# Neighbour gather moved from per-slot indirect DMA to an on-chip GpSimd indirect copy, with a channel-dealt table, regrouped quantile weights and a split first GIN matmul

A Trainium2 kernel in Tile, reviewed for correctness before it was run.

## The reference

~~~python
import numpy as np
import jax
import jax.numpy as jnp
def _softmax(x, axis=-1):
    return jax.nn.softmax(x, axis=axis)
def _gelu(x):
    return jax.nn.gelu(x, approximate=True)
def _silu(x):
    return jax.nn.silu(x)
def _sigmoid(x):
    return jax.nn.sigmoid(x)
def _layernorm(x, axis=-1, eps=1e-5):
    m = jnp.mean(x, axis=axis, keepdims=True)
    v = jnp.var(x, axis=axis, keepdims=True)
    return (x - m) / jnp.sqrt(v + eps)
def _scatter_add(tgt, idx, src, axis=0):
    return tgt.at[idx].add(src)
def _segment_sum(src, seg, n):
    return jax.ops.segment_sum(src, seg, n)
kernel_name = 'mk_adj_resnorm_d2_adj_64_f97448'
def setup_inputs(seed: int = 0):
    np.random.seed(seed)
    _w = jnp.asarray
    def _rec_inputs():
        import jax
        import jax.numpy as jnp
        _gk = jax.random.key(seed)
        x = -0.003407 + 1.001 * jax.random.normal(jax.random.fold_in(_gk, 1), (16, 1024, 64), jnp.float32)
        _a = jax.random.bernoulli(jax.random.fold_in(_gk, 2), 0.0078125, (16, 1024, 1024))
        _a = jnp.logical_or(_a, jnp.swapaxes(_a, -1, -2))
        _a = jnp.logical_or(_a, jnp.eye(1024, dtype=bool))
        _af = _a.astype(jnp.float32)
        adj = _af
        _nm = jnp.ones((16, 1024), dtype=bool)
        nodemask = _nm
        return x, adj, nodemask
    x, adj, nodemask = _rec_inputs()
    def _L0_gnn_setup():
        import jax, jax.numpy as jnp
        import numpy as np
        TAUS = [0.25, 0.5, 0.75]
        QWEIGHTS = [0.25, 0.5, 0.25]
        T_THRESH = 10
        K_DIL = 2
        EPS_GIN = 0.0
        def _dilate_adj(adj, mask):
            B, N, _ = adj.shape
            eye = jnp.eye(N, dtype=bool)
            adj_ = jnp.where(eye[None], 1.0, adj)
            nb = (adj_ > 0) & (~eye)[None]
            m = nb.sum(-1)
            rank = jnp.cumsum(nb, axis=-1) - 1
            skip = jnp.where(m > T_THRESH, (m + K_DIL - 1) // K_DIL, 1)
            do_dil = (skip > 1) & mask
            removed = nb & do_dil[..., None] & ((rank + 1) % skip[..., None] == 0)
            rem = removed | jnp.swapaxes(removed, 1, 2)
            return jnp.where(rem, 0.0, adj_)
        def _weighted_nanquantile_agg(x, valid):
            B, N, C = x.shape
            big = jnp.finfo(x.dtype).max / 4
            vals = jnp.where(valid[..., None], x[:, None, :, :], big)
            sv = jnp.sort(vals, axis=2)
            m = valid.sum(-1)
            mf = m.astype(x.dtype)
            def gather(idx):
                idxb = jnp.broadcast_to(idx[:, :, None, None], (B, N, 1, C))
                return jnp.take_along_axis(sv, idxb, axis=2)[:, :, 0, :]
            agg = jnp.zeros_like(x)
            for tau, wt in zip(TAUS, QWEIGHTS):
                pos = jnp.clip(tau * (mf - 1.0), 0.0)
                lo = jnp.floor(pos).astype(jnp.int32)
                hi = jnp.ceil(pos).astype(jnp.int32)
                frac = (pos - lo.astype(x.dtype))[..., None]
                q = gather(lo) * (1.0 - frac) + gather(hi) * frac
                agg = agg + wt * q
            return jnp.where((m > 0)[..., None], agg, 0.0)
        key = jax.random.key(seed)
        k0, k1, k2, k3 = jax.random.split(key, 4)
        B, N, C, H, CO = (4, 512, 64, 128, 64)
        x = jax.random.normal(k0, (B, N, C), dtype=jnp.float32)
        u = jax.random.uniform(k1, (B, N, N))
        a = (u < 0.03).astype(jnp.float32)
        adj = jnp.maximum(a, jnp.swapaxes(a, 1, 2))
        mask = jnp.broadcast_to(jnp.arange(N) < N - 32, (B, N))
        W1 = jax.random.normal(k2, (C, H), dtype=jnp.float32) * (1.0 / np.sqrt(C))
        b1 = jnp.zeros((H,), dtype=jnp.float32)
        W2 = jax.random.normal(k3, (H, CO), dtype=jnp.float32) * (1.0 / np.sqrt(H))
        b2 = jnp.zeros((CO,), dtype=jnp.float32)
        return {'x': x, 'adj': adj, 'mask': mask, 'W1': W1, 'b1': b1, 'W2': W2, 'b2': b2}
    _L0_gnn_all = _L0_gnn_setup()
    _L0_gnn_in = {k: v for k, v in _L0_gnn_all.items() if k in ('W1', 'b1', 'W2', 'b2', )}
    del _L0_gnn_all
    def _L1_gnn_setup():
        import jax, jax.numpy as jnp
        import numpy as np
        B, N, H = (4, 512, 64)
        key = jax.random.key(seed)
        ks = jax.random.split(key, 11)
        s = 0.05
        return {'t': jnp.float32(0.5), 'h': jax.random.normal(ks[0], (B, N, H), dtype=jnp.float32), 'adjacency': jax.random.uniform(ks[1], (B, N, N), dtype=jnp.float32), 'W1': jax.random.normal(ks[2], (2 * H, H), dtype=jnp.float32) * s, 'b1': jax.random.normal(ks[3], (H,), dtype=jnp.float32) * s, 'W2': jax.random.normal(ks[4], (H, H), dtype=jnp.float32) * s, 'b2': jax.random.normal(ks[5], (H,), dtype=jnp.float32) * s, 'E1': jax.random.normal(ks[6], (2 * H, H), dtype=jnp.float32) * s, 'be1': jax.random.normal(ks[7], (H,), dtype=jnp.float32) * s, 'E2': jax.random.normal(ks[8], (H, 1), dtype=jnp.float32) * s, 'be2': jax.random.normal(ks[9], (1,), dtype=jnp.float32) * s}
    _L1_gnn_all = _L1_gnn_setup()
    _L1_gnn_in = {k: v for k, v in _L1_gnn_all.items() if k in ('t', 'W1', 'b1', 'W2', 'b2', 'E1', 'be1', 'E2', 'be2', )}
    del _L1_gnn_all
    return {
        "x": x,
        "adj": adj,
        "nodemask": nodemask,
        "L0_gnn_W1": _L0_gnn_in["W1"],
        "L0_gnn_b1": _L0_gnn_in["b1"],
        "L0_gnn_W2": _L0_gnn_in["W2"],
        "L0_gnn_b2": _L0_gnn_in["b2"],
        "L1_gnn_t": _L1_gnn_in["t"],
        "L1_gnn_W1": _L1_gnn_in["W1"],
        "L1_gnn_b1": _L1_gnn_in["b1"],
        "L1_gnn_W2": _L1_gnn_in["W2"],
        "L1_gnn_b2": _L1_gnn_in["b2"],
        "L1_gnn_E1": _L1_gnn_in["E1"],
        "L1_gnn_be1": _L1_gnn_in["be1"],
        "L1_gnn_E2": _L1_gnn_in["E2"],
        "L1_gnn_be2": _L1_gnn_in["be2"],
    }
def reference(x, adj, nodemask, L0_gnn_W1, L0_gnn_b1, L0_gnn_W2, L0_gnn_b2, L1_gnn_t, L1_gnn_W1, L1_gnn_b1, L1_gnn_W2, L1_gnn_b2, L1_gnn_E1, L1_gnn_be1, L1_gnn_E2, L1_gnn_be2):
    import jax
    import jax.numpy as jnp
    def _L0_gnn_ref(x, adj, mask, W1, b1, W2, b2):
        import jax, jax.numpy as jnp
        import numpy as np
        TAUS = [0.25, 0.5, 0.75]
        QWEIGHTS = [0.25, 0.5, 0.25]
        T_THRESH = 10
        K_DIL = 2
        EPS_GIN = 0.0
        def _dilate_adj(adj, mask):
            B, N, _ = adj.shape
            eye = jnp.eye(N, dtype=bool)
            adj_ = jnp.where(eye[None], 1.0, adj)
            nb = (adj_ > 0) & (~eye)[None]
            m = nb.sum(-1)
            rank = jnp.cumsum(nb, axis=-1) - 1
            skip = jnp.where(m > T_THRESH, (m + K_DIL - 1) // K_DIL, 1)
            do_dil = (skip > 1) & mask
            removed = nb & do_dil[..., None] & ((rank + 1) % skip[..., None] == 0)
            rem = removed | jnp.swapaxes(removed, 1, 2)
            return jnp.where(rem, 0.0, adj_)
        def _weighted_nanquantile_agg(x, valid):
            B, N, C = x.shape
            big = jnp.finfo(x.dtype).max / 4
            vals = jnp.where(valid[..., None], x[:, None, :, :], big)
            sv = jnp.sort(vals, axis=2)
            m = valid.sum(-1)
            mf = m.astype(x.dtype)
            def gather(idx):
                idxb = jnp.broadcast_to(idx[:, :, None, None], (B, N, 1, C))
                return jnp.take_along_axis(sv, idxb, axis=2)[:, :, 0, :]
            agg = jnp.zeros_like(x)
            for tau, wt in zip(TAUS, QWEIGHTS):
                pos = jnp.clip(tau * (mf - 1.0), 0.0)
                lo = jnp.floor(pos).astype(jnp.int32)
                hi = jnp.ceil(pos).astype(jnp.int32)
                frac = (pos - lo.astype(x.dtype))[..., None]
                q = gather(lo) * (1.0 - frac) + gather(hi) * frac
                agg = agg + wt * q
            return jnp.where((m > 0)[..., None], agg, 0.0)
        dtp = x.dtype
        adj_d = _dilate_adj(adj, mask)
        agg = _weighted_nanquantile_agg(x, adj_d > 0)
        out = (1.0 + EPS_GIN) * x + agg
        h = jax.nn.relu(jnp.einsum('bnc,ch->bnh', out, W1) + b1)
        y = jnp.einsum('bnh,ho->bno', h, W2) + b2
        return y * mask[..., None].astype(dtp)
    def _L1_gnn_ref(t, h, adjacency, W1, b1, W2, b2, E1, be1, E2, be2):
        import jax, jax.numpy as jnp
        import numpy as np
        B, N, H = (4, 512, 64)
        messages = jnp.einsum('bij,bjh->bih', adjacency, h)
        node_in = jnp.concatenate([h, messages], axis=-1)
        dh = jnp.tanh(node_in @ W1 + b1) @ W2 + b2
        hd = h.shape[-1]
        pi = h @ E1[:hd]
        pj = h @ E1[hd:]
        eh = jnp.tanh(pi[:, :, None, :] + pj[:, None, :, :] + be1)
        edge_updates = (eh @ E2)[..., 0] + be2[0]
        _ = adjacency + edge_updates
        return dh
    x = _layernorm(x + _L0_gnn_ref(x, adj, nodemask, L0_gnn_W1, L0_gnn_b1, L0_gnn_W2, L0_gnn_b2), axis=-1)
    x = _layernorm(x + _L1_gnn_ref(L1_gnn_t, x, adj, L1_gnn_W1, L1_gnn_b1, L1_gnn_W2, L1_gnn_b2, L1_gnn_E1, L1_gnn_be1, L1_gnn_E2, L1_gnn_be2), axis=-1)
    return x
~~~

## The kernel before

This version passed the check below.

~~~python
from contextlib import ExitStack
import concourse.bass as bass
import concourse.tile as tile
from concourse import mybir
from concourse.bass import ds
from concourse.masks import make_identity
from concourse._compat import with_exitstack
F32 = mybir.dt.float32
F16 = mybir.dt.float16
BF16 = mybir.dt.bfloat16
I32 = mybir.dt.int32
U8 = mybir.dt.uint8
AF = mybir.ActivationFunctionType
ALU = mybir.AluOpType
AX = mybir.AxisListType
PSUM = bass.MemoryType.PSUM
P = 128
K = 40
BIG = 8.0e37
OOB = 65536.0
ROUND = 8388608.0
T_THRESH = 10.0
TAUS = ((0.25, 0.25), (0.5, 0.5), (0.75, 0.25))
EPS = 1e-5
@with_exitstack
def kernel_body(
    ctx: ExitStack,
    tc: tile.TileContext,
    x: bass.AP,
    adj: bass.AP,
    nodemask: bass.AP,
    w1a: bass.AP,
    b1a: bass.AP,
    w2a: bass.AP,
    b2a: bass.AP,
    w1b: bass.AP,
    b1b: bass.AP,
    w2b: bass.AP,
    b2b: bass.AP,
    out: bass.AP,
):
    nc = tc.nc
    B, N, C = x.shape
    H = w1a.shape[1]
    NT = N // P
    HALF = N // 2
    HT = NT // 2
    x_rows = x.rearrange("b n c -> (b n) c")
    const = ctx.enter_context(tc.tile_pool(name="const", bufs=1))
    rows = ctx.enter_context(tc.tile_pool(name="rows", bufs=2))
    held = ctx.enter_context(tc.tile_pool(name="held", bufs=NT))
    work = ctx.enter_context(tc.tile_pool(name="work", bufs=2))
    ps_t = ctx.enter_context(tc.tile_pool(name="ps_t", bufs=2, space=PSUM))
    ps_m = ctx.enter_context(tc.tile_pool(name="ps_m", bufs=2, space=PSUM))
    ident = const.tile([P, P], F32, name="ident")
    make_identity(nc, ident)
    ident_h = const.tile([P, P], BF16, name="ident_h")
    nc.vector.tensor_copy(ident_h, ident)
    off_diag = const.tile([P, P], BF16, name="off_diag")
    nc.vector.tensor_scalar(off_diag, ident, -1.0, 1.0, op0=ALU.mult, op1=ALU.add)
    upper = const.tile([P, P], F32, name="upper")
    nc.gpsimd.memset(upper, 1.0)
    nc.gpsimd.affine_select(out=upper, in_=upper, compare_op=ALU.is_ge, fill=0.0, base=0,
                            pattern=[[1, P]], channel_multiplier=-1)
    ones_row = const.tile([P, N], BF16, name="ones_row")
    nc.vector.memset(ones_row, 1.0)
    down = const.tile([P, N], F32, name="down")
    nc.gpsimd.iota(down, pattern=[[-1, N]], base=N, channel_multiplier=0,
                   allow_small_or_imprecise_dtypes=True)
    slot = const.tile([P, K], F32, name="slot")
    nc.gpsimd.iota(slot, pattern=[[1, K]], base=0, channel_multiplier=0,
                   allow_small_or_imprecise_dtypes=True)
    big = const.tile([P, 1], F32, name="big")
    nc.vector.memset(big, BIG)
    eps = const.tile([P, 1], F32, name="eps")
    nc.vector.memset(eps, EPS)
    degree = const.tile([P, B * NT], F32, name="degree")
    def row_of(v, n, name):
        t = const.tile([P, n], F32, name=name)
        nc.sync.dma_start(t, bass.AP(tensor=v.tensor, offset=v.offset, ap=[[0, P], [1, n]]))
        return t
    def column_of(v, n, name):
        t = const.tile([n, 1], F32, name=name)
        nc.sync.dma_start(t, v.rearrange("(n o) -> n o", o=1))
        return t
    def matrix_of(v, name):
        t = const.tile(list(v.shape), F32, name=name)
        nc.sync.dma_start(t, v)
        return t
    w1a_s, w2a_s = matrix_of(w1a, "w1a_s"), matrix_of(w2a, "w2a_s")
    w1b_s, w2b_s = matrix_of(w1b, "w1b_s"), matrix_of(w2b, "w2b_s")
    b1a_c, b1b_c = column_of(b1a, H, "b1a_c"), column_of(b1b, C, "b1b_c")
    b2a_r, b2b_r = row_of(b2a, C, "b2a_r"), row_of(b2b, C, "b2b_r")
    mask = const.tile([P, B * NT], F32, name="mask")
    mask_u8 = const.tile([B * NT, P], U8, name="mask_u8")
    nc.sync.dma_start(mask_u8, nodemask.rearrange("b (t p) -> (b t) p", p=P))
    mask_f = const.tile([B * NT, P], F32, name="mask_f")
    nc.vector.tensor_scalar(mask_f, mask_u8, 0.0, None, op0=ALU.not_equal)
    mask_p = ps_m.tile([P, 512], F32, name="mask_p", tag="m")
    nc.tensor.transpose(mask_p[:, :B * NT], mask_f, ident[:B * NT, :B * NT])
    nc.scalar.copy(mask, mask_p[:, :B * NT])
    def bcast(v, n):
        return v[:, :, None].to_broadcast([v.shape[0], v.shape[1], n])
    def load_x(b):
        t = work.tile([P, NT, C], F32, name="x_s")
        nc.sync.dma_start(t, x[b].rearrange("(t p) c -> p t c", p=P))
        return t
    def dilate(adj_b, mask_b):
        adj_t = work.tile([P, NT, N], F32, name="adj_t", bufs=1)
        kept, removed = [], []
        for t in range(NT):
            blk = slice(t * P, (t + 1) * P)
            a = rows.tile([P, N], F32, name="a", bufs=3)
            nc.sync.dma_start(a, adj_b[blk, :])
            for h in range(2):
                p = ps_t.tile([P, HT, P], F32, name="p_adj", tag="ta")
                for j in range(HT):
                    col = (h * HT + j) * P
                    nc.tensor.transpose(p[:, j, :], a[:, col:col + P], ident)
                nc.scalar.copy(adj_t[:, h * HT:(h + 1) * HT, blk], p)
            nb = rows.tile([P, N], BF16, name="nb")
            nc.vector.tensor_scalar(nb, a, 0.0, None, op0=ALU.is_gt)
            nc.vector.tensor_mul(nb[:, blk], nb[:, blk], off_diag)
            rank = rows.tile([P, N], F16, name="rank", bufs=1)
            nc.vector.tensor_tensor_scan(rank, ones_row, nb, 0.0, op0=ALU.mult, op1=ALU.add)
            s = rows.tile([P, 6], F32, name="s", bufs=3)
            m, skip, do, t1, t2 = (s[:, i:i + 1] for i in range(5))
            nc.vector.tensor_copy(m, rank[:, N - 1:N])
            nc.vector.tensor_scalar(skip, m, 0.5, 0.25, op0=ALU.mult, op1=ALU.add)
            nc.vector.tensor_scalar(skip, skip, ROUND, -ROUND, op0=ALU.add, op1=ALU.add)
            nc.vector.tensor_scalar(do, m, T_THRESH, mask_b[:, t:t + 1], op0=ALU.is_gt, op1=ALU.mult)
            nc.vector.tensor_scalar(t1, skip, 1.0, do, op0=ALU.add, op1=ALU.mult)
            nc.vector.tensor_scalar(t1, t1, -1.0, None, op0=ALU.add)
            nc.vector.tensor_scalar(t2, skip, 2.0, 1.0, op0=ALU.mult, op1=ALU.add)
            nc.vector.tensor_scalar(t2, t2, do, -1.0, op0=ALU.mult, op1=ALU.add)
            hit = rows.tile([P, N], BF16, name="hit", bufs=1)
            nc.vector.tensor_scalar(hit, rank, t1, None, op0=ALU.is_equal)
            nc.vector.scalar_tensor_tensor(hit, rank, t2, hit, op0=ALU.is_equal, op1=ALU.add)
            r = held.tile([P, N], BF16, name="removed")
            nc.vector.tensor_mul(r, hit, nb)
            k = held.tile([P, N], BF16, name="kept")
            nc.vector.tensor_sub(k, nb, r)
            removed.append(r)
            kept.append(k)
        return adj_t, kept, removed
    def neighbours(t, kept, removed, deg):
        blk = slice(t * P, (t + 1) * P)
        p = ps_t.tile([P, N], BF16, name="p_rem", tag="tr")
        for j in range(NT):
            nc.tensor.transpose(p[:, j * P:(j + 1) * P], removed[j][:, blk], ident_h)
        v = rows.tile([P, N], BF16, name="valid")
        nc.vector.scalar_tensor_tensor(v, p, 0.5, kept[t], op0=ALU.is_lt, op1=ALU.mult, accum_out=deg)
        nc.vector.tensor_add(v[:, blk], v[:, blk], ident_h)
        nc.vector.tensor_scalar(deg, deg, 1.0, None, op0=ALU.add)
        return v
    def layer_norm(s, dst):
        st = work.tile([P, 3, NT], F32, name="ln_st")
        nc.vector.tensor_reduce(st[:, 0], s, AX.X, ALU.add)
        nc.vector.tensor_scalar(st[:, 0], st[:, 0], 1.0 / C, None, op0=ALU.mult)
        nc.vector.tensor_sub(s, s, bcast(st[:, 0], C))
        sq = work.tile([P, NT, C], F32, name="ln_sq", bufs=1)
        nc.scalar.activation(sq, s, AF.Square)
        nc.vector.tensor_reduce(st[:, 1], sq, AX.X, ALU.add)
        nc.scalar.activation(st[:, 2], st[:, 1], AF.Sqrt, bias=eps, scale=1.0 / C)
        nc.vector.reciprocal(st[:, 2], st[:, 2])
        nc.vector.tensor_mul(dst, s, bcast(st[:, 2], C))
    def finish(out_b, x_s, mask_b, adj_t, terms):
        p_y = ps_m.tile([P, NT, C], F32, name="p_y", tag="y", bufs=1)
        for h in range(2):
            g_t = work.tile([C, HALF], F32, name="g_t")
            for t in range(HT):
                p = ps_m.tile([P, 512], F32, name="p_g", tag="g", bufs=1)
                todo = terms(h * HT + t)
                for i, term in enumerate(todo):
                    nc.tensor.matmul(p[:C, :P], term, ident, start=(i == 0), stop=(i == len(todo) - 1))
                nc.scalar.copy(g_t[:, t * P:(t + 1) * P], p[:C, :P])
            p = ps_m.tile([P, 512], F32, name="p_h", tag="m")
            nc.tensor.matmul(p[:H, :HALF], w1a_s, g_t, start=True, stop=True)
            h_t = work.tile([H, HALF], F32, name="h_t")
            nc.scalar.activation(h_t, p[:H, :HALF], AF.Relu, bias=b1a_c)
            for t in range(HT):
                nc.tensor.matmul(p_y[:, h * HT + t, :], h_t[:, t * P:(t + 1) * P], w2a_s,
                                 start=True, stop=True)
        y = work.tile([P, NT, C], F32, name="y", bufs=1)
        nc.vector.tensor_add(y, p_y, b2a_r[:, None, :].to_broadcast([P, NT, C]))
        nc.vector.tensor_mul(y, y, bcast(mask_b, C))
        nc.vector.tensor_add(y, y, x_s)
        x1 = work.tile([P, NT, C], F32, name="x1", bufs=1)
        layer_norm(y, x1)
        p_d = ps_m.tile([P, NT, C], F32, name="p_d", tag="y", bufs=1)
        for h in range(2):
            cols = slice(h * HALF, (h + 1) * HALF)
            node_t = work.tile([2 * C, HALF], F32, name="node_t")
            p = ps_m.tile([P, 512], F32, name="p_x", tag="m")
            for t in range(HT):
                nc.tensor.transpose(p[:C, t * P:(t + 1) * P], x1[:, h * HT + t, :], ident)
            nc.scalar.copy(node_t[:C], p[:C, :HALF])
            p = ps_m.tile([P, 512], F32, name="p_msg", tag="m")
            for j in range(NT):
                nc.tensor.matmul(p[C:2 * C, :HALF], x1[:, j, :], adj_t[:, j, cols],
                                 start=(j == 0), stop=(j == NT - 1))
            nc.scalar.copy(node_t[C:], p[C:2 * C, :HALF])
            p = ps_m.tile([P, 512], F32, name="p_z", tag="m")
            nc.tensor.matmul(p[:C, :HALF], w1b_s, node_t, start=True, stop=True)
            z_t = work.tile([C, HALF], F32, name="z_t")
            nc.scalar.activation(z_t, p[:C, :HALF], AF.Tanh, bias=b1b_c)
            for t in range(HT):
                nc.tensor.matmul(p_d[:, h * HT + t, :], z_t[:, t * P:(t + 1) * P], w2b_s,
                                 start=True, stop=True)
        d = work.tile([P, NT, C], F32, name="d", bufs=1)
        nc.vector.tensor_add(d, p_d, b2b_r[:, None, :].to_broadcast([P, NT, C]))
        nc.vector.tensor_add(d, d, x1)
        o = work.tile([P, NT, C], F32, name="o")
        layer_norm(d, o)
        nc.sync.dma_start(out_b.rearrange("(t p) c -> p t c", p=P), o)
    def exchange(dst, src, lo, n, k, j, up):
        s = src[:, lo:lo + n, :].rearrange("p (q k) c -> p q k c", k=k)
        d = dst[:, lo:lo + n, :].rearrange("p (q k) c -> p q k c", k=k)
        ways = ((0, 2, True), (1, 2, False)) if up is None else ((0, 1, up),)
        for first, step, asc in ways:
            if first >= n // k:
                continue
            sv = s[:, first::step].rearrange("p q (m two j) c -> p q m two (j c)", two=2, j=j)
            dv = d[:, first::step].rearrange("p q (m two j) c -> p q m two (j c)", two=2, j=j)
            low, high = (0, 1) if asc else (1, 0)
            nc.vector.tensor_tensor(dv[:, :, :, low], sv[:, :, :, 0], sv[:, :, :, 1], op=ALU.min)
            nc.vector.tensor_tensor(dv[:, :, :, high], sv[:, :, :, 0], sv[:, :, :, 1], op=ALU.max)
    def sort40(a, b):
        cur, oth = a, b
        for k in (2, 4, 8):
            j = k // 2
            while j:
                exchange(oth, cur, 0, 40, k, j, None)
                cur, oth = oth, cur
                j //= 2
        assert cur is a
        for k in (16, 32):
            j = k // 2
            while j:
                exchange(oth, cur, 0, 32, k, j, None if k < 32 else False)
                cur, oth = oth, cur
                j //= 2
        assert cur is b
        nc.vector.tensor_tensor(b[:, 32:40, :], b[:, 0:8, :], a[:, 32:40, :], op=ALU.max)
        nc.vector.tensor_tensor(b[:, 0:8, :], b[:, 0:8, :], a[:, 32:40, :], op=ALU.min)
        for j in (16, 8):
            exchange(oth, cur, 0, 32, 2 * j, j, True)
            cur, oth = oth, cur
        for j in (4, 2, 1):
            exchange(oth, cur, 0, 40, 2 * j, j, True)
            cur, oth = oth, cur
        assert cur is a
    def quantile_weights(deg):
        w = work.tile([P, NT, K], F32, name="qw")
        pos = work.tile([P, NT], F32, name="pos")
        hat = work.tile([P, NT, K], F32, name="hat")
        slots = slot[:, None, :].to_broadcast([P, NT, K])
        for i, (tau, share) in enumerate(TAUS):
            nc.vector.tensor_scalar(pos, deg, -1.0, tau, op0=ALU.add, op1=ALU.mult)
            nc.vector.tensor_sub(hat, slots, bcast(pos, K))
            nc.scalar.activation(hat, hat, AF.Abs)
            nc.scalar.activation(hat, hat, AF.Relu, bias=1.0, scale=-1.0)
            if i == 0:
                nc.vector.tensor_scalar(w, hat, share, None, op0=ALU.mult)
            else:
                nc.vector.scalar_tensor_tensor(w, hat, share, w, op0=ALU.mult, op1=ALU.add)
        return w
    with tc.tile_pool(name="sorts", bufs=2) as sorts:
        for b in range(B):
            own = slice(b * NT, (b + 1) * NT)
            deg = degree[:, own]
            x_s = load_x(b)
            adj_t, kept, removed = dilate(adj[b], mask[:, own])
            key = sorts.tile([P, NT, K], F32, name="key")
            idx = sorts.tile([P, NT, K], I32, name="idx")
            gathered = []
            for t in range(NT):
                v = neighbours(t, kept, removed, deg[:, t:t + 1])
                code = rows.tile([P, N], F32, name="code")
                nc.vector.tensor_mul(code, v, down)
                for r in range(0, K, 8):
                    nc.vector.max(key[:, t, r:r + 8], code)
                    if r + 8 < K:
                        nc.vector.match_replace(code, key[:, t, r:r + 8], code, 0.0)
                skip = rows.tile([P, K], F32, name="skip")
                nc.vector.tensor_scalar(skip, key[:, t], 0.5, OOB, op0=ALU.is_lt, op1=ALU.mult)
                nc.vector.scalar_tensor_tensor(idx[:, t], skip, float((b + 1) * N), key[:, t],
                                               op0=ALU.add, op1=ALU.subtract)
            weights = quantile_weights(deg)
            def terms(t):
                g = sorts.tile([P, K, C], F32, name="g", bufs=3)
                nc.scalar.copy(g.rearrange("p k c -> p (k c)"), big.to_broadcast([P, K * C]))
                for k in range(K):
                    nc.gpsimd.indirect_dma_start(
                        out=g[:, k, :], out_offset=None, in_=x_rows,
                        in_offset=bass.IndirectOffsetOnAxis(ap=idx[:, t, k:k + 1], axis=0),
                        bounds_check=B * N - 1, oob_is_err=False)
                h = sorts.tile([P, K, C], F32, name="h")
                sort40(g, h)
                nc.vector.tensor_mul(h, g, bcast(weights[:, t], C))
                return [x_s[:, t, :]] + [h[:, k, :] for k in range(K)]
            finish(out[b], x_s, mask[:, own], adj_t, terms)
    most = const.tile([P, 1], F32, name="most")
    nc.vector.tensor_reduce(most, degree, AX.X, ALU.max)
    most_p = ps_m.tile([P, 512], F32, name="most_p", tag="m")
    nc.tensor.transpose(most_p[:1, :P], most, ident)
    most_1 = const.tile([1, 1], F32, name="most_1")
    nc.vector.tensor_reduce(most_1, most_p[:1, :P], AX.X, ALU.max)
    most_i = const.tile([1, 1], I32, name="most_i")
    nc.vector.tensor_copy(most_i, most_1)
    largest = nc.values_load(most_i[0:1, 0:1], min_val=0, max_val=N)
    with tc.tile_pool(name="dense", bufs=1) as dense, tc.If(largest > K), tc.For_i(0, B, 1) as b:
        x_s = load_x(b)
        mask_b = dense.tile([P, NT], F32, name="mask_b")
        nc.vector.tensor_copy(mask_b, mask[:, ds(b * NT, NT)])
        adj_t, kept, removed = dilate(adj[b], mask_b)
        deg = dense.tile([P, NT], F32, name="deg")
        val = dense.tile([P, NT, N], BF16, name="val")
        val_t = dense.tile([P, NT, N], BF16, name="val_t")
        for t in range(NT):
            v = neighbours(t, kept, removed, deg[:, t:t + 1])
            nc.vector.tensor_copy(val[:, t], v)
            p = ps_t.tile([P, NT, P], BF16, name="p_val", tag="tr")
            for j in range(NT):
                nc.tensor.transpose(p[:, j, :], v[:, j * P:(j + 1) * P], ident_h)
            nc.scalar.copy(val_t[:, :, t * P:(t + 1) * P], p)
        shift = dense.tile([P, len(TAUS), NT], F32, name="shift")
        for i, (tau, _) in enumerate(TAUS):
            nc.vector.tensor_scalar(shift[:, i], deg, -tau, tau - 1.0, op0=ALU.mult, op1=ALU.add)
        agg = dense.tile([P, NT, C], F32, name="agg")
        with tc.For_i(0, C, 1) as c:
            x_c = dense.tile([P, NT, 1], F32, name="x_c")
            nc.vector.tensor_copy(x_c, x_s[:, :, ds(c, 1)])
            x_r = dense.tile([P, NT, P], F32, name="x_r")
            for h in range(2):
                p = ps_t.tile([P, HT, P], F32, name="p_row", tag="ta")
                for j in range(HT):
                    nc.tensor.transpose(p[:, j, :], x_c[:, h * HT + j, :].to_broadcast([P, P]), ident)
                nc.scalar.copy(x_r[:, h * HT:(h + 1) * HT], p)
            before = dense.tile([P, NT, NT, P], BF16, name="before")
            for k in range(NT):
                x_k = x_c[:, k, :]
                if k:
                    nc.vector.tensor_scalar(before[:, k, :k], x_r[:, :k], x_k, None, op0=ALU.is_gt)
                if k + 1 < NT:
                    nc.vector.tensor_scalar(before[:, k, k + 1:], x_r[:, k + 1:], x_k, None, op0=ALU.is_ge)
                nc.vector.scalar_tensor_tensor(before[:, k, k], x_r[:, k], x_k, upper,
                                               op0=ALU.is_equal, op1=ALU.mult)
                nc.vector.scalar_tensor_tensor(before[:, k, k], x_r[:, k], x_k, before[:, k, k],
                                               op0=ALU.is_gt, op1=ALU.add)
            part = dense.tile([P, NT, 2], F32, name="part")
            for t in range(NT):
                for h in range(2):
                    cols = slice(h * HALF, (h + 1) * HALF)
                    js = slice(h * HT, (h + 1) * HT)
                    p = ps_m.tile([P, 512], F32, name="p_cnt", tag="m")
                    for k in range(NT):
                        nc.tensor.matmul(p[:, :HALF], val_t[:, k, t * P:(t + 1) * P],
                                         before[:, k, js].rearrange("p q j -> p (q j)"),
                                         start=(k == 0), stop=(k == NT - 1))
                    w = dense.tile([P, HALF], F32, name="w", bufs=2)
                    for i, (_, share) in enumerate(TAUS):
                        u = dense.tile([P, HALF], F32, name="u", bufs=2)
                        nc.scalar.activation(u, p[:, :HALF], AF.Abs, bias=shift[:, i, t:t + 1])
                        nc.scalar.activation(u, u, AF.Relu, bias=1.0, scale=-1.0)
                        if i == 0:
                            nc.vector.tensor_scalar(w, u, share, None, op0=ALU.mult)
                        else:
                            nc.vector.scalar_tensor_tensor(w, u, share, w, op0=ALU.mult, op1=ALU.add)
                    nc.vector.tensor_mul(w, w, val[:, t, cols])
                    nc.vector.scalar_tensor_tensor(w, w, 1.0, x_r[:, js].rearrange("p q j -> p (q j)"),
                                                   op0=ALU.mult, op1=ALU.mult,
                                                   accum_out=part[:, t, h:h + 1])
            nc.vector.tensor_add(agg[:, :, ds(c, 1)], part[:, :, 0:1], part[:, :, 1:2])
        finish(out[b], x_s, mask_b, adj_t, lambda t: [x_s[:, t, :], agg[:, t, :]])
_INS = ["x", "adj", "nodemask", "L0_gnn_W1", "L0_gnn_b1", "L0_gnn_W2", "L0_gnn_b2",
        "L1_gnn_W1", "L1_gnn_b1", "L1_gnn_W2", "L1_gnn_b2"]
def kernel(**inputs):
    import numpy as _np
    import concourse.bacc as _bacc
    import concourse.tile as _tile
    from concourse import mybir as _mybir
    from concourse.bass_utils import run_bass_kernel_spmd as _run
    nc = _bacc.Bacc("TRN2", target_bir_lowering=False, num_devices=1)
    arrays, args = {}, []
    for name in _INS:
        a = _np.ascontiguousarray(inputs[name])
        if a.dtype == _np.bool_:
            a = a.view(_np.uint8)
        arrays[f"in_{name}_dram"] = a
        args.append(nc.dram_tensor(f"in_{name}_dram", a.shape, _mybir.dt.from_np(a.dtype), kind="ExternalInput").ap())
    shape = inputs["x"].shape
    args.append(nc.dram_tensor("out_0_dram", shape, _mybir.dt.float32, kind="ExternalOutput").ap())
    with _tile.TileContext(nc) as tc:
        kernel_body(tc, *args)
    r = _run(nc, [arrays], core_ids=[0])
    return r.results[0]["out_0_dram"]
~~~

## The change

The sparse path used to issue 40 indirect DMAs per 128-node tile to fetch neighbour rows from DRAM. This version builds a channel-dealt copy of each graph's features in SBUF, where partition (g, q) holds channels 4q..4q+3 of every node plus one row of BIG. `indirect_copy` then gathers each 16-partition group's neighbours from that table. The sort runs unchanged in the new layout, the weights are spread to it with a block-diagonal matmul, and W1 is applied to the aggregate by accumulating small per-group matmuls onto the W1·x product. Several buffers are trimmed to make room for the table.

~~~diff
--- before.py
+++ after.py
@@ -9,16 +9,18 @@
 F16 = mybir.dt.float16
 BF16 = mybir.dt.bfloat16
 I32 = mybir.dt.int32
 U8 = mybir.dt.uint8
+U16 = mybir.dt.uint16
 AF = mybir.ActivationFunctionType
 ALU = mybir.AluOpType
 AX = mybir.AxisListType
 PSUM = bass.MemoryType.PSUM
 P = 128
+G = 8
+R = P // G
 K = 40
 BIG = 8.0e37
-OOB = 65536.0
 ROUND = 8388608.0
 T_THRESH = 10.0
 TAUS = ((0.25, 0.25), (0.5, 0.5), (0.75, 0.25))
 EPS = 1e-5
@@ -44,9 +46,9 @@
     H = w1a.shape[1]
     NT = N // P
     HALF = N // 2
     HT = NT // 2
-    x_rows = x.rearrange("b n c -> (b n) c")
+    E = C // R
     const = ctx.enter_context(tc.tile_pool(name="const", bufs=1))
     rows = ctx.enter_context(tc.tile_pool(name="rows", bufs=2))
     held = ctx.enter_context(tc.tile_pool(name="held", bufs=NT))
     work = ctx.enter_context(tc.tile_pool(name="work", bufs=2))
@@ -69,10 +71,8 @@
                    allow_small_or_imprecise_dtypes=True)
     slot = const.tile([P, K], F32, name="slot")
     nc.gpsimd.iota(slot, pattern=[[1, K]], base=0, channel_multiplier=0,
                    allow_small_or_imprecise_dtypes=True)
-    big = const.tile([P, 1], F32, name="big")
-    nc.vector.memset(big, BIG)
     eps = const.tile([P, 1], F32, name="eps")
     nc.vector.memset(eps, EPS)
     degree = const.tile([P, B * NT], F32, name="degree")
     def row_of(v, n, name):
@@ -88,8 +88,30 @@
         nc.sync.dma_start(t, v)
         return t
     w1a_s, w2a_s = matrix_of(w1a, "w1a_s"), matrix_of(w2a, "w2a_s")
     w1b_s, w2b_s = matrix_of(w1b, "w1b_s"), matrix_of(w2b, "w2b_s")
+    block = const.tile([P, P], F32, name="block")
+    nc.gpsimd.memset(block, 1.0)
+    block_v = block.rearrange("p (g r) -> p g r", r=R)
+    nc.gpsimd.affine_select(out=block_v, in_=block_v, compare_op=ALU.is_ge, fill=0.0, base=0,
+                            pattern=[[-R, G], [0, R]], channel_multiplier=1)
+    nc.gpsimd.affine_select(out=block_v, in_=block_v, compare_op=ALU.is_ge, fill=0.0, base=R - 1,
+                            pattern=[[R, G], [0, R]], channel_multiplier=-1)
+    place = const.tile([P, R], F32, name="place")
+    nc.vector.tensor_reduce(place, ident.rearrange("p (g r) -> p r g", r=R), AX.X, ALU.add)
+    deal = const.tile([C, E, P], F32, name="deal")
+    for e in range(E):
+        nc.vector.tensor_copy(deal[:, e].rearrange("c (g q) -> c g q", q=R),
+                              ident[:C, :C].rearrange("c (q e) -> c e q", e=E)[:, e:e + 1, :]
+                              .to_broadcast([C, G, R]))
+    w1a_g = const.tile([P, E, H], F32, name="w1a_g")
+    for g in range(G):
+        nc.sync.dma_start(w1a_g[g * R:(g + 1) * R], w1a.rearrange("(q e) h -> q e h", e=E))
+    w1a_m = const.tile([P, 2, E, H], F32, name="w1a_m")
+    odd = const.tile([P, 1], F32, name="odd")
+    nc.vector.tensor_reduce(odd, ident.rearrange("p (h two r) -> p two h r", two=2, r=R)[:, 1], AX.XY, ALU.add)
+    nc.vector.tensor_scalar(w1a_m[:, 1], w1a_g, odd, None, op0=ALU.mult)
+    nc.vector.tensor_sub(w1a_m[:, 0], w1a_g, w1a_m[:, 1])
     b1a_c, b1b_c = column_of(b1a, H, "b1a_c"), column_of(b1b, C, "b1b_c")
     b2a_r, b2b_r = row_of(b2a, C, "b2a_r"), row_of(b2b, C, "b2b_r")
     mask = const.tile([P, B * NT], F32, name="mask")
     mask_u8 = const.tile([B * NT, P], U8, name="mask_u8")
@@ -109,9 +131,9 @@
         adj_t = work.tile([P, NT, N], F32, name="adj_t", bufs=1)
         kept, removed = [], []
         for t in range(NT):
             blk = slice(t * P, (t + 1) * P)
-            a = rows.tile([P, N], F32, name="a", bufs=3)
+            a = rows.tile([P, N], F32, name="a")
             nc.sync.dma_start(a, adj_b[blk, :])
             for h in range(2):
                 p = ps_t.tile([P, HT, P], F32, name="p_adj", tag="ta")
                 for j in range(HT):
@@ -163,20 +185,34 @@
         nc.vector.tensor_reduce(st[:, 1], sq, AX.X, ALU.add)
         nc.scalar.activation(st[:, 2], st[:, 1], AF.Sqrt, bias=eps, scale=1.0 / C)
         nc.vector.reciprocal(st[:, 2], st[:, 2])
         nc.vector.tensor_mul(dst, s, bcast(st[:, 2], C))
-    def finish(out_b, x_s, mask_b, adj_t, terms):
+    def finish(out_b, x_s, mask_b, adj_t, terms, gathered=None):
         p_y = ps_m.tile([P, NT, C], F32, name="p_y", tag="y", bufs=1)
         for h in range(2):
-            g_t = work.tile([C, HALF], F32, name="g_t")
+            g_t = work.tile([C, HALF], F32, name="g_t", bufs=1)
+            agg_g = work.tile([P, HT, R, E], F32, name="agg_g", bufs=1)
             for t in range(HT):
                 p = ps_m.tile([P, 512], F32, name="p_g", tag="g", bufs=1)
                 todo = terms(h * HT + t)
                 for i, term in enumerate(todo):
                     nc.tensor.matmul(p[:C, :P], term, ident, start=(i == 0), stop=(i == len(todo) - 1))
                 nc.scalar.copy(g_t[:, t * P:(t + 1) * P], p[:C, :P])
+                if gathered is not None:
+                    p = ps_m.tile([P, 512], F32, name="p_a", tag="g", bufs=1)
+                    parts = gathered(h * HT + t)
+                    for i, part in enumerate(parts):
+                        nc.tensor.matmul(p[:, :C], ident, part, start=(i == 0), stop=(i == len(parts) - 1))
+                    nc.scalar.copy(agg_g[:, t].rearrange("p r e -> p (r e)"), p[:, :C])
             p = ps_m.tile([P, 512], F32, name="p_h", tag="m")
-            nc.tensor.matmul(p[:H, :HALF], w1a_s, g_t, start=True, stop=True)
+            nc.tensor.matmul(p[:H, :HALF], w1a_s, g_t, start=True, stop=gathered is None)
+            if gathered is not None:
+                p_v = p[:H, :HALF].rearrange("p (t g r) -> p t g r", t=HT, r=R)
+                for g in range(G):
+                    for e in range(E):
+                        pair = slice(g // 2 * 2 * R, (g // 2 + 1) * 2 * R)
+                        nc.tensor.matmul(p_v[:, :, g, :], w1a_m[pair, g % 2, e, :], agg_g[pair, :, :, e],
+                                         start=False, stop=(g == G - 1 and e == E - 1))
             h_t = work.tile([H, HALF], F32, name="h_t")
             nc.scalar.activation(h_t, p[:H, :HALF], AF.Relu, bias=b1a_c)
             for t in range(HT):
                 nc.tensor.matmul(p_y[:, h * HT + t, :], h_t[:, t * P:(t + 1) * P], w2a_s,
@@ -264,43 +300,62 @@
                 nc.vector.tensor_scalar(w, hat, share, None, op0=ALU.mult)
             else:
                 nc.vector.scalar_tensor_tensor(w, hat, share, w, op0=ALU.mult, op1=ALU.add)
         return w
+    def table_of(x_s, pool):
+        table = pool.tile([P, N + 1, E], F32, name="table", bufs=1)
+        for h in range(2):
+            p = ps_t.tile([P, HT, P], F32, name="p_tab", tag="ta")
+            for j in range(HT):
+                nc.tensor.transpose(p[:C, j, :], x_s[:, h * HT + j, :], ident)
+            x_t = pool.tile([C, HALF], F32, name="x_t", bufs=1)
+            nc.scalar.copy(x_t, p[:C].rearrange("p j n -> p (j n)"))
+            for e in range(E):
+                p = ps_m.tile([P, 512], F32, name="p_e", tag="m")
+                nc.tensor.matmul(p[:, :HALF], deal[:, e], x_t, start=True, stop=True)
+                nc.scalar.copy(table[:, h * HALF:(h + 1) * HALF, e], p[:, :HALF])
+        nc.gpsimd.memset(table[:, N:], BIG)
+        return table
     with tc.tile_pool(name="sorts", bufs=2) as sorts:
         for b in range(B):
             own = slice(b * NT, (b + 1) * NT)
             deg = degree[:, own]
             x_s = load_x(b)
+            table = table_of(x_s, sorts)
             adj_t, kept, removed = dilate(adj[b], mask[:, own])
             key = sorts.tile([P, NT, K], F32, name="key")
-            idx = sorts.tile([P, NT, K], I32, name="idx")
-            gathered = []
+            idx = sorts.tile([P, NT, K], U16, name="idx")
             for t in range(NT):
                 v = neighbours(t, kept, removed, deg[:, t:t + 1])
                 code = rows.tile([P, N], F32, name="code")
                 nc.vector.tensor_mul(code, v, down)
                 for r in range(0, K, 8):
                     nc.vector.max(key[:, t, r:r + 8], code)
                     if r + 8 < K:
                         nc.vector.match_replace(code, key[:, t, r:r + 8], code, 0.0)
-                skip = rows.tile([P, K], F32, name="skip")
-                nc.vector.tensor_scalar(skip, key[:, t], 0.5, OOB, op0=ALU.is_lt, op1=ALU.mult)
-                nc.vector.scalar_tensor_tensor(idx[:, t], skip, float((b + 1) * N), key[:, t],
-                                               op0=ALU.add, op1=ALU.subtract)
+                nc.vector.tensor_scalar(idx[:, t], key[:, t], -float(E), float(N * E),
+                                        op0=ALU.mult, op1=ALU.add)
             weights = quantile_weights(deg)
-            def terms(t):
-                g = sorts.tile([P, K, C], F32, name="g", bufs=3)
-                nc.scalar.copy(g.rearrange("p k c -> p (k c)"), big.to_broadcast([P, K * C]))
-                for k in range(K):
-                    nc.gpsimd.indirect_dma_start(
-                        out=g[:, k, :], out_offset=None, in_=x_rows,
-                        in_offset=bass.IndirectOffsetOnAxis(ap=idx[:, t, k:k + 1], axis=0),
-                        bounds_check=B * N - 1, oob_is_err=False)
-                h = sorts.tile([P, K, C], F32, name="h")
+            def gathered(t):
+                g = sorts.tile([P, K, C], F32, name="g")
+                for lo, hi in ((0, 14), (14, 28), (28, 40)):
+                    nc.gpsimd.indirect_copy(g[:, lo:hi].rearrange("p k (r e) -> p (k r) e", e=E), table,
+                                            idx[:, t, lo:hi], i_know_this_is_slow=True)
+                h = sorts.tile([P, K, C], F32, name="h", bufs=1)
                 sort40(g, h)
-                nc.vector.tensor_mul(h, g, bcast(weights[:, t], C))
-                return [x_s[:, t, :]] + [h[:, k, :] for k in range(K)]
-            finish(out[b], x_s, mask[:, own], adj_t, terms)
+                spread = sorts.tile([P, K, R], F32, name="spread", bufs=1)
+                nc.gpsimd.tensor_tensor(spread, weights[:, t, :, None].to_broadcast([P, K, R]),
+                                        place[:, None, :].to_broadcast([P, K, R]), op=ALU.mult)
+                for k0 in range(0, K, K // 2):
+                    ks = slice(k0, k0 + K // 2)
+                    p = ps_m.tile([P, 512], F32, name="p_w", tag="m")
+                    nc.tensor.matmul(p[:, :K // 2 * R], block, spread[:, ks].rearrange("p k r -> p (k r)"),
+                                     start=True, stop=True)
+                    nc.vector.tensor_mul(h[:, ks].rearrange("p k (r e) -> p (k r) e", e=E),
+                                         g[:, ks].rearrange("p k (r e) -> p (k r) e", e=E),
+                                         p[:, :K // 2 * R, None].to_broadcast([P, K // 2 * R, E]))
+                return [h[:, k, :] for k in range(K)]
+            finish(out[b], x_s, mask[:, own], adj_t, lambda t: [x_s[:, t, :]], gathered)
     most = const.tile([P, 1], F32, name="most")
     nc.vector.tensor_reduce(most, degree, AX.X, ALU.max)
     most_p = ps_m.tile([P, 512], F32, name="most_p", tag="m")
     nc.tensor.transpose(most_p[:1, :P], most, ident)
@@ -357,11 +412,11 @@
                     for k in range(NT):
                         nc.tensor.matmul(p[:, :HALF], val_t[:, k, t * P:(t + 1) * P],
                                          before[:, k, js].rearrange("p q j -> p (q j)"),
                                          start=(k == 0), stop=(k == NT - 1))
-                    w = dense.tile([P, HALF], F32, name="w", bufs=2)
+                    w = dense.tile([P, HALF], F32, name="w")
                     for i, (_, share) in enumerate(TAUS):
-                        u = dense.tile([P, HALF], F32, name="u", bufs=2)
+                        u = dense.tile([P, HALF], F32, name="u")
                         nc.scalar.activation(u, p[:, :HALF], AF.Abs, bias=shift[:, i, t:t + 1])
                         nc.scalar.activation(u, u, AF.Relu, bias=1.0, scale=-1.0)
                         if i == 0:
                             nc.vector.tensor_scalar(w, u, share, None, op0=ALU.mult)
~~~

## The check

The check is the build for the chip, then a run in the instruction-level simulator with its race detector on. The run must end, and the outputs must be finite and agree with the reference within bounds. The ways it can end:

A. it passes
B. a data race: two accesses to the same memory (SBUF, PSUM or DRAM) that nothing orders, a PSUM bank conflict among them
C. a semaphore race: a wait that different increments can meet, or an increment or clear that is not ordered with a wait and can change what the wait sees
D. deadlock or hang: instructions wait on each other for ever, whether the build finds the cycle, the simulator stops, or the run times out
E. NaN or inf turns up in an output or on the way
F. wrong values: finite, but they differ from the reference by more than the check allows
G. a read of memory that was never written or still holds another tile's data, or an access out of bounds
H. the build refuses the kernel: no space, an operand or instruction that the hardware rules do not allow, or a check of the builder such as low-precision accumulation
I. the chip stops the program with an error

## The review, before the run

Sizes: N=1024, C=64, H=128, NT=8, HALF=512, G=8, R=16, E=4.

**Gather layout.** `deal[c, e, (g q)]` is 1 where c = 4q+e. The `p_e` matmul therefore puts x[n, 4q+e] on partition (g, q), and the copy stores it at `table[:, n, e]`. All four e, both halves and row N (`memset(table[:, N:], BIG)`) are written, so nothing is read uninitialised.

The key is N−j or 0, so `-E*key + N*E` gives 4j, or 4096 for an empty slot. The largest read is elements 4096..4099 of 4100, and this is exact in U16. The output view `p (k r) e` needs index k·16+r to come from partition r, column k of the group, with offsets counted in elements. The code is consistent with that reading throughout. The slices 0–14, 14–28 and 28–40 cover K once.

**Weights.** `place[p, r]` is 1 when p%16 = r, and the two `affine_select` calls leave `block` as 16×16 diagonal blocks. `block.T @ spread` gives the weight of node (g, r) on every partition of group g. Each half has 20·16 = 320 columns, within one bank. Empty slots sort last, and BIG times a zero weight is 0, so there is no inf or NaN.

**Split W1.** `w1a_m[:, 1]` keeps odd groups and `[:, 0]` even groups. A 32-partition pair therefore contributes only group g's 16 rows. Output columns t·128+g·16+r are the correct node order. The first matmul has `start=True` over all 512 columns and sets every written-bit, so the 32 `start=False` matmuls accumulate. The final stop precedes the Relu read, and Tile orders that read behind all the writes.

**PSUM banks.** `ta` 2, `tr` 2, `m` 2, `y` 1 and `g` 1 make exactly 8. `p_a` shares `g` with `p_g`, but `p_g` is copied out before `p_a` is first written. `p_w` takes `m` before `p_h` does. Program order always finds a free slot, so no slot cycle exists.

**SBUF, bytes per partition.** const is about 20.3k, rows 28.8k, held 32.8k and work 69.9k, about 151.7k in all. sorts adds 55.6k for 207.3k, and dense adds 59.6k for 211.4k. The Trainium skill's SBUF page leaves about 208 KiB (212,992) usable. It fits, with only about 1.6k spare. Cutting `w` and `u` to one buffer is what makes dense fit.

**Buffer reuse.** `h`, `spread`, `table`, `x_t`, `g_t` and `agg_g` have one slot each. Each successor's first write follows the predecessor's last read in code order, so this costs overlap and not correctness. In the dense call `agg_g` is created but never written, so it takes no slot.

**Numerics.** Selection matmuls are fp32 with ones and zeros. W1·x + W1·agg differs from W1·(x+agg) only by rounding.

**Least trusted place:** `nc.tensor.matmul(p_v[:, :, g, :], w1a_m[pair, g % 2, e, :], agg_g[pair, :, :, e], ...)`.
- Operands start at partitions 0, 32, 64 and 96. The Trainium skill's TensorE page lists 96 as a legal row-tile start, but a stricter builder would refuse it.
- Consecutive pairs are different row tiles writing one bank. The Trainium skill's PSUM page says such writes collide on silicon if concurrent. They are same-engine writes in program order, and different g write disjoint columns, so a simulator that runs matmuls one after another sees nothing. A detector that models row tiles as concurrent would object.

The other build-time doubt is `indirect_copy`'s operand limits. Splitting into pieces of at most 224 indices suggests they were respected.

Chances: A 0.61, B 0.11, C 0.01, D 0.03, E 0.02, F 0.07, G 0.03, H 0.11, I 0.01.

Forecast: A

## The result

The version failed with a data race.

~~~text
PsumBankConflict: PSUM bank conflict (core 0): PE WRITE(p_h_1172) and the earlier PE WRITE(p_h_1172) both use PSUM bank 5, partitions 0-31, and nothing orders them: the earlier instruction is PE instruction #410 and engine PE is only synchronized with PE instructions through #401. PSUM collision: two Tensor Engine matmuls from different row tiles (stationary operands at SBUF partitions 0 and 32, tiling mode 32x128) write the same PSUM bank quadrant (partitions 0-127 and 0-127) without ordering. The PE array runs different row tiles of one tiling mode concurrently; on trn2 this is NRT error 1004 (PSUM_COLLISION) at 4 or more fp32 columns per matmul and silently wrong sums at 1-2 columns. Order the two with a semaphore wait, or put them on different banks. (neuron-cc's scheduler fences such pairs, in a pass concourse does not run; Tile serializes the accesses to each PSUM bank.)
Prior Instruction I-1181 :  PE Matmult out=[dt.float32@p_h_1172_set+16:[[512, 128], [128, 4], [1, 16]]] in=[dt.float32@agg_g_691_set+3:[[256, 32], [4, 64]], dt.float32@w1a_m_122_set+896:[[1024, 32], [1, 128]]] start_tensor_calc=False stop_tensor_calc=False tile_size=(32, 128) tile_position=(0, 0) 
Current Instruction I-1182 :  PE Matmult out=[dt.float32@p_h_1172_set+32:[[512, 128], [128, 4], [1, 16]]] in=[dt.float32@agg_g_691_set+8192:[[256, 32], [4, 64]], dt.float32@w1a_m_122_set+32768:[[1024, 32], [1, 128]]] start_tensor_calc=False stop_tensor_calc=False tile_size=(32, 128) tile_position=(32, 0) 
~~~

## The repair

A later version passed the same check. Against the failing version:

~~~diff
--- before.py
+++ after.py
@@ -106,11 +106,9 @@
     w1a_g = const.tile([P, E, H], F32, name="w1a_g")
     for g in range(G):
         nc.sync.dma_start(w1a_g[g * R:(g + 1) * R], w1a.rearrange("(q e) h -> q e h", e=E))
-    w1a_m = const.tile([P, 2, E, H], F32, name="w1a_m")
-    odd = const.tile([P, 1], F32, name="odd")
-    nc.vector.tensor_reduce(odd, ident.rearrange("p (h two r) -> p two h r", two=2, r=R)[:, 1], AX.XY, ALU.add)
-    nc.vector.tensor_scalar(w1a_m[:, 1], w1a_g, odd, None, op0=ALU.mult)
-    nc.vector.tensor_sub(w1a_m[:, 0], w1a_g, w1a_m[:, 1])
+    w1a_m = const.tile([P, G, E, H], F32, name="w1a_m")
+    for g in range(G):
+        nc.vector.tensor_scalar(w1a_m[:, g], w1a_g, block[:, g * R:g * R + 1], None, op0=ALU.mult)
     b1a_c, b1b_c = column_of(b1a, H, "b1a_c"), column_of(b1b, C, "b1b_c")
     b2a_r, b2b_r = row_of(b2a, C, "b2a_r"), row_of(b2b, C, "b2b_r")
     mask = const.tile([P, B * NT], F32, name="mask")
@@ -140,7 +138,7 @@
                     col = (h * HT + j) * P
                     nc.tensor.transpose(p[:, j, :], a[:, col:col + P], ident)
                 nc.scalar.copy(adj_t[:, h * HT:(h + 1) * HT, blk], p)
-            nb = rows.tile([P, N], BF16, name="nb")
+            nb = rows.tile([P, N], BF16, name="nb", bufs=1)
             nc.vector.tensor_scalar(nb, a, 0.0, None, op0=ALU.is_gt)
             nc.vector.tensor_mul(nb[:, blk], nb[:, blk], off_diag)
             rank = rows.tile([P, N], F16, name="rank", bufs=1)
@@ -170,7 +168,7 @@
         p = ps_t.tile([P, N], BF16, name="p_rem", tag="tr")
         for j in range(NT):
             nc.tensor.transpose(p[:, j * P:(j + 1) * P], removed[j][:, blk], ident_h)
-        v = rows.tile([P, N], BF16, name="valid")
+        v = rows.tile([P, N], BF16, name="valid", bufs=1)
         nc.vector.scalar_tensor_tensor(v, p, 0.5, kept[t], op0=ALU.is_lt, op1=ALU.mult, accum_out=deg)
         nc.vector.tensor_add(v[:, blk], v[:, blk], ident_h)
         nc.vector.tensor_scalar(deg, deg, 1.0, None, op0=ALU.add)
@@ -209,15 +207,14 @@
                 p_v = p[:H, :HALF].rearrange("p (t g r) -> p t g r", t=HT, r=R)
                 for g in range(G):
                     for e in range(E):
-                        pair = slice(g // 2 * 2 * R, (g // 2 + 1) * 2 * R)
-                        nc.tensor.matmul(p_v[:, :, g, :], w1a_m[pair, g % 2, e, :], agg_g[pair, :, :, e],
+                        nc.tensor.matmul(p_v[:, :, g, :], w1a_m[:, g, e, :], agg_g[:, :, :, e],
                                          start=False, stop=(g == G - 1 and e == E - 1))
             h_t = work.tile([H, HALF], F32, name="h_t")
             nc.scalar.activation(h_t, p[:H, :HALF], AF.Relu, bias=b1a_c)
             for t in range(HT):
                 nc.tensor.matmul(p_y[:, h * HT + t, :], h_t[:, t * P:(t + 1) * P], w2a_s,
                                  start=True, stop=True)
-        y = work.tile([P, NT, C], F32, name="y", bufs=1)
+        y = work.tile([P, NT, C], F32, name="y_d", bufs=1)
         nc.vector.tensor_add(y, p_y, b2a_r[:, None, :].to_broadcast([P, NT, C]))
         nc.vector.tensor_mul(y, y, bcast(mask_b, C))
         nc.vector.tensor_add(y, y, x_s)
@@ -243,10 +240,10 @@
             for t in range(HT):
                 nc.tensor.matmul(p_d[:, h * HT + t, :], z_t[:, t * P:(t + 1) * P], w2b_s,
                                  start=True, stop=True)
-        d = work.tile([P, NT, C], F32, name="d", bufs=1)
+        d = work.tile([P, NT, C], F32, name="y_d", bufs=1)
         nc.vector.tensor_add(d, p_d, b2b_r[:, None, :].to_broadcast([P, NT, C]))
         nc.vector.tensor_add(d, d, x1)
-        o = work.tile([P, NT, C], F32, name="o")
+        o = work.tile([P, NT, C], F32, name="o", bufs=1)
         layer_norm(d, o)
         nc.sync.dma_start(out_b.rearrange("(t p) c -> p t c", p=P), o)
     def exchange(dst, src, lo, n, k, j, up):
@@ -326,7 +323,7 @@
             idx = sorts.tile([P, NT, K], U16, name="idx")
             for t in range(NT):
                 v = neighbours(t, kept, removed, deg[:, t:t + 1])
-                code = rows.tile([P, N], F32, name="code")
+                code = rows.tile([P, N], F32, name="code", bufs=1)
                 nc.vector.tensor_mul(code, v, down)
                 for r in range(0, K, 8):
                     nc.vector.max(key[:, t, r:r + 8], code)
~~~

## Which parts matter

Each of these was run through the same check:

- only the part of the repair at lines 109 to 113 (from `w1a_m = const.tile([P, 2, E, H], F32, name="w1a_m")`) of the failing version: was refused by the build ("ValueError: Not enough space for pool "sorts" with 54.28125 kb per partition, max_allocated=0 in MemoryType.SB. There was 47.71875 kb per partition left /   Pool allocated at kernel.py:316 /   line 448, in kernel: kernel_body(tc, *args)")
- only the part of the repair at lines 212 to 213 (from `pair = slice(g // 2 * 2 * R, (g // 2 + 1) * 2 * R)`) of the failing version: was refused by the build ("IndexError: index 2 for dimension 1 is out of range [0, 2) for [128, 2, 4, 128]. Note bass does not support negative indexing. /   line 449, in kernel: kernel_body(tc, *args) /   line 356, in kernel_body: finish(out[b], x_s, mask[:, own], adj_t, lambda t: [x_s[:, t, :]], gathered)")
- the repair without its part at lines 109 to 113 (from `w1a_m = const.tile([P, 2, E, H], F32, name="w1a_m")`) of the failing version: was refused by the build ("IndexError: index 2 for dimension 1 is out of range [0, 2) for [128, 2, 4, 128]. Note bass does not support negative indexing. /   line 449, in kernel: kernel_body(tc, *args) /   line 356, in kernel_body: finish(out[b], x_s, mask[:, own], adj_t, lambda t: [x_s[:, t, :]], gathered)")
- the repair without its part at lines 143 to 143 (from `nb = rows.tile([P, N], BF16, name="nb")`) of the failing version: was refused by the build ("ValueError: Not enough space for pool "dense" with 58.25 kb per partition, max_allocated=0 in MemoryType.SB. There was 57.71875 kb per partition left /   Pool allocated at kernel.py:364 /   line 447, in kernel: kernel_body(tc, *args)")
- the repair without its part at lines 173 to 173 (from `v = rows.tile([P, N], BF16, name="valid")`) of the failing version: was refused by the build ("ValueError: Not enough space for pool "dense" with 58.25 kb per partition, max_allocated=0 in MemoryType.SB. There was 57.71875 kb per partition left /   Pool allocated at kernel.py:364 /   line 447, in kernel: kernel_body(tc, *args)")
- the repair without its part at lines 220 to 220 (from `y = work.tile([P, NT, C], F32, name="y", bufs=1)`) of the failing version: was refused by the build ("ValueError: Not enough space for pool "dense" with 58.25 kb per partition, max_allocated=0 in MemoryType.SB. There was 57.71875 kb per partition left /   Pool allocated at kernel.py:364 /   line 447, in kernel: kernel_body(tc, *args)")

## Why

The fault is in the loop that adds W1·aggregate onto W1·x:

`pair = slice(g // 2 * 2 * R, (g // 2 + 1) * 2 * R)`
`nc.tensor.matmul(p_v[:, :, g, :], w1a_m[pair, g % 2, e, :], agg_g[pair, :, :, e], ...)`

With R = 16, `pair` is a slice of 32 partitions starting at 0, 32, 64 or 96. Each such matmul occupies one 32-row tile of the PE array, at the row where its operands start. All of them write the same tile `p`, which is one bank, and all 128 of its partitions because H = 128.

The message's offsets identify the two instructions.
- **Earlier one:** it writes `p_h` at column 16, so g = 1. It reads `agg_g` at element 3, so e = 3. Its weights start at 896 = 1·512 + 3·128, which confirms both. Its tile position is (0, 0).
- **Current one:** it writes at column 32, so g = 2. It reads `agg_g` at 8192 = 32·256, which is partition 32 with e = 0. Its weights start at 32768 = 32·1024. Its tile position is (32, 0).

These are consecutive trips of the g and e loops, at the first change of `pair`. The eight matmuls for g = 0 and g = 1 share row tile 0 and draw no complaint among themselves. The step to g = 2 changes the row tile while the bank stays the same. Each write is 4·16 = 64 fp32 columns.

The tool says that PE runs different row tiles of one tiling mode concurrently. It also reports that PE is synchronised with its own instructions only through #401, while the earlier write is #410. So no wait separates the two. The disjoint columns (16–31 and 32–47 of each 128) do not help, because the conflict is counted per bank and quadrant.

Two parts of the repair remove it, and they only work together. `w1a_m` becomes `[P, G, E, H]`, and `block[:, g * R:g * R + 1]` zeroes every row outside group g's 16 partitions. The matmul then reads `w1a_m[:, g, e, :]` and `agg_g[:, :, :, e]` over all 128 partitions. Every matmul of the loop is now a full-height one, so there are no separate row tiles left to overlap. The zero rows add nothing, so the sum is the same. This is a cure and does not merely quiet the check.

The runs of parts show that neither half builds alone. The new indexing with the old `w1a_m` was refused with `index 2 for dimension 1 is out of range [0, 2)`. The new `w1a_m` alone ran out of space: pool "sorts" wanted 54.28125 kb and 47.71875 kb were left.

The remaining lines only pay for memory. `w1a_m` grows from 4 KiB to 16 KiB per partition. Single buffers for `nb` (2), `valid` (2), `o` (2) and `code` (4), plus the shared tag `y_d` (2), give back 12 KiB. Leaving out the `nb`, `valid` or `y` part was refused, with 58.25 kb wanted for "dense" and 57.71875 kb left. By the same arithmetic the `o` and `code` parts are needed too (not run).

The evidence does not settle why Tile placed no wait between these matmuls. It also does not show whether keeping the 32-row slices with an explicit wait, or one bank per row tile, would pass (not run). The failing run ended at its first conflict, so it says nothing of the later row-tile changes at 64 and 96.

## On a chip

Yes: the Trainium skill's PSUM page reports, measured on trn2, that two TensorE writes from different row tiles of one tiling mode into one bank and quadrant raise error 1004 at four or more fp32 columns per matmul. Each of these matmuls writes 64, and the tool's message states the same consequence; the kernel itself was not run on a chip here.

## The review in hindsight

The review named the exact line as the least trusted and stated the mechanism: "Consecutive pairs are different row tiles writing one bank." It then gave B only 0.11 and forecast A.

The step that went wrong is "They are same-engine writes in program order, and different g write disjoint columns, so a simulator that runs matmuls one after another sees nothing." It let issue order on one engine count as order. Its next sentence rightly allowed that "A detector that models row tiles as concurrent would object", but the forecast gave that case little weight.

The PSUM page the review cites puts the limit at bank and quadrant, with error 1004 from four columns up. The code gives HT·R = 64 columns per matmul, all 128 output partitions and one bank. The TensorE page it cites shows row tiles starting about 4 ns apart, so the "if concurrent" was already answered. The check runs with a race detector, so a documented hardware collision with no wait in between should have carried most of the probability.

The layout, slot and space arguments held up: the run got past the build, and the repair leaves the gather and the weight spreading as they were.

## What to carry to other kernels

When matmuls slice their contraction to fewer than 128 partitions, list each one's start partition and output bank. Two different row tiles of one tiling mode writing one bank and quadrant need a wait or an explicit drain between them or separate banks, even on one engine, in program order and with disjoint columns. Where the sums must accumulate in one bank, zero-padding the weights to full height removes the row tiles; check that the other operand's added rows hold written, finite values, as `agg_g` does here, because zero times NaN or inf is NaN. Budget the larger weight tile, because here it cost 12 KiB per partition that other buffers had to give up.
